# A change to a kernel

A Trainium2 kernel in raw Bass for eight cores. Each change is traced through the code before it is run; then its result is given, and at the end why.

## The inputs

From the reference program:

~~~python
kernel_name = 'mk_seq_preln_d1_jaxref_1024_f81518'
def setup_inputs(seed: int = 0):
    np.random.seed(seed)
    _w = jnp.asarray
    def _L0_attn_setup():
        import jax, jax.numpy as jnp
        import numpy as np
        EPS = 1e-08
        key = jax.random.key(seed)
        k0, k1, k2, k3 = jax.random.split(key, 4)
        B, S, D = (8, 2048, 1024)
        scale = 1.0 / np.sqrt(D)
        x = jax.random.normal(k0, (B, S, D), dtype=jnp.float32)
        Wq = jax.random.normal(k1, (D, D), dtype=jnp.float32) * scale
        Wk = jax.random.normal(k2, (D, D), dtype=jnp.float32) * scale
        Wv = jax.random.normal(k3, (D, D), dtype=jnp.float32) * scale
        return {'x': x, 'Wq': Wq, 'Wk': Wk, 'Wv': Wv}
    _L0_attn_in = _L0_attn_setup()
    def _L0_ffn_setup():
        import jax, jax.numpy as jnp
        import numpy as np
        BLOCK = 16
        _GRID = jnp.array([0.0, 0.5, 1.0, 1.5, 2.0, 3.0, 4.0, 6.0], dtype=jnp.float32)
        _MID = jnp.array([0.25, 0.75, 1.25, 1.75, 2.5, 3.5, 5.0], dtype=jnp.float32)
        def fp4_quant_dequant(x):
            shape = x.shape
            xb = x.reshape(shape[:-1] + (shape[-1] // BLOCK, BLOCK))
            scale = jnp.max(jnp.abs(xb), axis=-1, keepdims=True) / 6.0
            scale = jnp.maximum(scale, jnp.float32(1e-12))
            xn = xb / scale
            idx = jnp.searchsorted(_MID, jnp.abs(xn))
            q = _GRID[idx] * jnp.sign(xn) * scale
            return q.reshape(shape)
        def fp4_linear(x, w):
            xq = fp4_quant_dequant(x)
            wq = fp4_quant_dequant(w)
            return jnp.einsum('bsk,nk->bsn', xq, wq)
        key = jax.random.key(seed)
        k1, k2, k3, k4 = jax.random.split(key, 4)
        H, I = (1024, 2816)
        x = jax.random.normal(k1, (4, 4096, H), dtype=jnp.float32)
        w_gate = jax.random.normal(k2, (I, H), dtype=jnp.float32) * 0.02
        w_up = jax.random.normal(k3, (I, H), dtype=jnp.float32) * 0.02
        w_down = jax.random.normal(k4, (H, I), dtype=jnp.float32) * 0.02
        return {'x': x, 'w_gate': w_gate, 'w_up': w_up, 'w_down': w_down}
    _L0_ffn_in = _L0_ffn_setup()
    _d = {
        "L0_attn_x": _L0_attn_in["x"],
        "L0_attn_Wq": _L0_attn_in["Wq"],
        "L0_attn_Wk": _L0_attn_in["Wk"],
        "L0_attn_Wv": _L0_attn_in["Wv"],
        "L0_ffn_w_gate": _L0_ffn_in["w_gate"],
        "L0_ffn_w_up": _L0_ffn_in["w_up"],
        "L0_ffn_w_down": _L0_ffn_in["w_down"],
    }
    _x0 = _d["L0_attn_x"]
    _d["L0_attn_x"] = jax.random.normal(jax.random.fold_in(jax.random.key(seed), 1), (32, 2048, 1024), dtype=_x0.dtype)
    del _x0
    return _d
~~~

## The kernel

This version passes the check below. Parts that the changes do not touch are left out, as marked.

~~~python
import numpy as np
import ml_dtypes
import contextlib
import concourse.bass as bass
import concourse.mybir as mybir
from concourse.bass_utils import run_bass_kernel_spmd
dt = mybir.dt
F32, F16, I16 = dt.float32, dt.float16, dt.int16
ALU = mybir.AluOpType
ACT = mybir.ActivationFunctionType
AX = mybir.AxisListType
D = 1024
DFF = 2816
NCORES = 8
_c = np.float64(np.pi) / 512.0
PI_HI = float(np.float32(_c))
PI_LO = float(np.float32(_c - np.float64(np.float32(_c))))
SCALE_UP = 16384.0
ACT_CONSTS = [1e-8]
INV_N2 = 2.0 / 1024.0
_CONST_CACHE = {}
def host_consts():
    if _CONST_CACHE:
        return _CONST_CACHE
    e = np.arange(512, dtype=np.int64)
    f = np.concatenate([np.arange(0, 512, 2), np.arange(1, 512, 2)]).astype(np.int64)
    fc = np.concatenate([f, [512]])
    mc = ((256 - np.outer(e, fc) + 512) % 1024) - 512
    ms = ((-np.outer(e, f[1:]) + 512) % 1024) - 512
    mc[mc == -512] = 0
    ms[ms == -512] = 0
    MF = np.concatenate([mc, ms], axis=1).astype(np.int16)
    t = np.arange(128)
    U = ((t[:, None] <= t[None, :]) * (2.0 / 1024.0)).astype(np.float16)
    _CONST_CACHE.update(MF=MF, U=U, IDENT=np.eye(128, dtype=np.float16))
    return _CONST_CACHE
def build(nb, seq):
    NT = nb * (seq // 128)
    NCH = seq // 128
    rows = nb * seq
    nc = bass.Bass("TRN2", target_bir_lowering=False)
    h_x = nc.dram_tensor("x", [rows, D], F32, kind="ExternalInput").ap()
    h_wq = nc.dram_tensor("wq", [D, D], F32, kind="ExternalInput").ap()
    h_wk = nc.dram_tensor("wk", [D, D], F32, kind="ExternalInput").ap()
    h_wv = nc.dram_tensor("wv", [D, D], F32, kind="ExternalInput").ap()
    h_wg = nc.dram_tensor("wg", [DFF, D], F32, kind="ExternalInput").ap()
    h_wu = nc.dram_tensor("wu", [DFF, D], F32, kind="ExternalInput").ap()
    h_wd = nc.dram_tensor("wd", [D, DFF], F32, kind="ExternalInput").ap()
    h_mf = nc.dram_tensor("mf", [D // 2, D], I16, kind="ExternalInput").ap()
    h_u = nc.dram_tensor("u", [128, 128], F16, kind="ExternalInput").ap()
    h_id = nc.dram_tensor("ident", [128, 128], F16, kind="ExternalInput").ap()
    h_out = nc.dram_tensor("out", [rows, D], F32, kind="ExternalOutput").ap()
    h_x2 = nc.dram_tensor("x2spill", [rows, D], F32, kind="Internal").ap()
    h_wuT = nc.dram_tensor("wuT", [128, 8 * DFF], F16, kind="Internal").ap()
    h_wdT = nc.dram_tensor("wdT", [128, 22 * D], F16, kind="Internal").ap()
    es = contextlib.ExitStack()
    SB = lambda n, s, d=F32: es.enter_context(nc.sbuf_tensor(n, s, d))
    SEM = lambda n: es.enter_context(nc.semaphore(n))
    cpool = SB("cpool", [128, len(ACT_CONSTS)])
    for i, v in enumerate(ACT_CONSTS):
        nc.const_aps.register(F32, v, cpool[:, i:i + 1])
    u16 = SB("u16", [128, 128], F16)
    r16 = SB("r16", [128, 128], F16)
    id16 = SB("id16", [128, 128], F16)
    mhalf = SB("mhalf", [128, 1])
    NXA = 7
    NQ = 2
    lsum = [SB(f"lsum_{r}", [128, 1]) for r in range(2)]
    lneg = [SB(f"lneg_{r}", [128, 1]) for r in range(2)]
    lsq = [SB(f"lsq_{r}", [128, 1]) for r in range(2)]
    vtmp = SB("vtmp", [128, 1])
    rsn = SB("rsn", [128, 1])
    nmn = SB("nmn", [128, NXA])
    rp1 = SB("rp1", [128, NXA])
    qbm = SB("qbm", [128, 64])
    qinv = SB("qinv", [128, 64])
    qsd = [SB(f"qsd_{r}", [128, 64]) for r in range(2)]
    st2 = [SB(f"st2_{r}", [128, 12]) for r in range(2)]
    mv2 = [SB(f"mv2_{r}", [128, 2]) for r in range(2)]
    ve2 = [SB(f"ve2_{r}", [128, 1]) for r in range(2)]
    rs2 = [SB(f"rs2_{r}", [128, 1]) for r in range(2)]
    nm2 = [SB(f"nm2_{r}", [128, 1]) for r in range(2)]
    xbm = SB("xbm", [128, 64])
    xsd = SB("xsd", [128, 64])
    xiv = SB("xiv", [128, 64])
    hbm, hsd, hiv = qbm, qsd[0], qinv
    P0, P1, PSD = [es.enter_context(nc.psum_tensor(n, [128, D], F32)) for n in ("ps0", "ps1", "psd")]
    PST = [es.enter_context(nc.psum_tensor(f"pst{i}", [128, D], F16)) for i in range(2)]
    with contextlib.ExitStack() as scope1:
        S1 = lambda n, s, d=F32: scope1.enter_context(nc.sbuf_tensor(n, s, d))
        F16b = S1("f16b", [128, 4 * D], F16)
        We = [S1("we_0", [128, 4 * D], F16)]
        Wo = [S1("wo_0", [128, 4 * D], F16)]
        wf = [S1(f"wf_{i}", [128, 2, D]) for i in range(2)]
        qnp = S1("qnp", [128, D], F16)
    WgT = SB("wgT", [128, 8 * DFF], F16)
    with contextlib.ExitStack() as scopeA:
        SA = lambda n, s, d=F32: scopeA.enter_context(nc.sbuf_tensor(n, s, d))
        G16 = {k: SA(f"g16_{k}", [128, 8 * D], F16) for k in "kqv"}
        A16 = SA("a16", [128, 8 * 512], F16)
        with contextlib.ExitStack() as scopeW:
            wf.append(scopeW.enter_context(nc.sbuf_tensor("wf_2", [128, 2, D], F32)))
        x_last = SA(f"x_{NXA - 1}", [128, D])
        xpad = SA("xpad", [128, D])
        x_sb = [SA(f"x_{i}", [128, D]) for i in range(NXA - 1)] + [x_last]
        xln = [SA(f"xln_{r}", [128, D], F16) for r in range(2)]
        xlnT = [SA(f"xlnT_{r}", [128, 8, 128], F16) for r in range(2)]
        fkq = [SA(f"fkq_{r}", [128, 2, D], F16) for r in range(2)]
        qraw = [SA(f"qraw_{i}", [128, D]) for i in range(2)]
        qn = SA("qn", [128, D], F16)
        q16 = [SA(f"q16_{i}", [128, D], F16) for i in range(2)]
        qT = [SA(f"qT_{i}", [128, 8, 128], F16) for i in range(2)]
        with contextlib.ExitStack() as scopeP:
            SP_ = lambda n, s, d=F32: scopeP.enter_context(nc.sbuf_tensor(n, s, d))
            We.append(SP_("we_1", [128, 4 * D], F16))
            Wo.append(SP_("wo_1", [128, 4 * D], F16))
# ... lines 117 to 121 left out
        kq = [SA(f"kq_{r}", [128, 2, D], F16) for r in range(2)]
        z_s = [SA(f"z_{r}", [128, D], F16) for r in range(2)]
        zx = SA("zx", [128, D], F16)
        wx = SA("wx", [128, D], F16)
        w_s = [SA(f"w_{r}", [128, D], F16) for r in range(2)]
        wT = [SA(f"wT_{r}", [128, 8, 128], F16) for r in range(2)]
    SB2 = SB
    WuT = SB2("wuT_sb", [128, 8 * DFF], F16)
    WdT = SB2("wdT_sb", [128, 22 * D], F16)
    NX = 5
    xr = [SB2(f"xr_{i}", [128, D]) for i in range(1, NX)]
    xr = [SB2("xr_0", [128, D])] + xr
    xf = SB2("xf", [128, D])
    xn = SB2("xn", [128, D], F16)
    xq = [SB2(f"xq_{r}", [128, D], F16) for r in range(2)]
    xqT = [SB2(f"xqT_{r}", [128, 8, 128], F16) for r in range(2)]
    sil = [SB2(f"sil_{i}", [128, 512]) for i in range(3)]
    hf = [SB2(f"hf_{m}", [128, 1024]) for m in range(3)]
    hn = SB2("hn", [128, 1024], F16)
    hq = [SB2(f"hq_{m}", [128, 1024], F16) for m in range(2)]
    hqT = [SB2(f"hqT_{r}", [128, 22, 128], F16) for r in range(2)]
    JCH = [(o, min(512, DFF - o)) for o in range(0, DFF, 512)]
    SEC = [(0, 1024), (1024, 1024), (2048, 768)]
    NJ = len(JCH)
    jobs = [("u", i, 0, D) for i in range(22)] + [("g", i, 0, D) for i in range(22)]
    for i in range(8):
        for off in range(0, DFF, D):
            jobs.append(("d", i, off, min(D, DFF - off)))
    NW = len(jobs)
    h_wsrc = {"g": h_wg, "u": h_wu, "d": h_wd}
    NQST = [sum(1 for j in range(r, NW, 2) if jobs[j][0] != "g") for r in range(2)]
    NPRE = 8
    def jobs_of(i):
        if i < 0:
            return list(range(NPRE))
        return [NPRE + i] if NPRE + i < NW else []
    PRO = NT - 3
    assert NW - NPRE <= PRO - 1
    s_const, s_u, s_ang, s_sin = map(SEM, ("const", "u", "ang", "sin"))
    s_mf = [SEM(f"mf{i}") for i in range(4)]
    s_wf = [SEM(f"wf{i}") for i in range(3)]
    s_we, s_wo, s_gpe, s_g, s_r16 = map(SEM, ("we", "wo", "gpe", "g", "r16"))
    s_id, s_tr, s_te = map(SEM, ("idl", "tr", "te"))
    s_a = SEM("a")
    s_x = [SEM(f"xld{i}") for i in range(NXA)]
    s_st = [SEM(f"st{i}") for i in range(NXA)]
    s_ls, s_ln, s_lq, s_rs, s_xln = map(SEM, ("ls", "ln", "lq", "rs", "xln"))
    s_k, s_q, s_v, s_cu, s_cr, s_inv = map(SEM, ("k", "q", "v", "cu", "cr", "inv"))
    s_ek, s_eq, s_ev, s_sq, s_ua, s_ch = map(SEM, ("ek", "eq", "ev", "sq", "ua", "ch"))
    s_un, s_z, s_w, s_x2 = map(SEM, ("un", "z", "w", "x2"))
    s_qld = [SEM("qld0"), SEM("qld1")]
    s_qz = SEM("qz")
    s_qs = SEM("qs")
    s_qst = [SEM("qst0"), SEM("qst1")]
    s_wu = [SEM(f"wu{j}") for j in range(NJ)]
    s_wd = [SEM(f"wd{m}") for m in range(3)]
    s_xr = [SEM(f"xr{i}") for i in range(NX)]
    s_bn2, s_rs2, s_xf = map(SEM, ("bn2", "rs2", "xf"))
    s_xqz = SEM("xqz")
    s_gu, s_sil, s_h, s_hqz = map(SEM, ("gu", "sil", "h", "hqz"))
    s_dn, s_res = map(SEM, ("dn", "res"))
    s_out = [SEM(f"out{i}") for i in range(NX)]
    def b3(ap):
        return ap.rearrange("p (b k) -> p b k", k=16)
    def bc(ap, n):
        return ap.unsqueeze(2).broadcast_to((128, n, 16))
    def by_half(ap):
        return ap.rearrange("p (h g f) -> p g h f", h=2, g=2)
    def PSG(n):
        return (P0, P1, PSD)[n % 3]
    def jobs_k(i):
        return {0: [0, 1], 1: [5]}.get(i, [])
    def jobs_q(i):
        return {0: [2, 3], 1: [6]}.get(i, [])
    def jobs_v(i):
        return {0: [4], 1: [7]}.get(i, []) + (jobs_of(i - 1) if i >= 1 else [])
    def flips():
        yield from (("a", ec) for ec in range(4))
        yield from (("x", t) for t in range(2))
        for i in range(NT):
            yield from (("j", j) for j in jobs_k(i))
            if i >= 2:
                yield ("w", i - 2)
            yield from (("j", j) for j in jobs_q(i))
            if 1 <= i and i + 1 < NT:
                yield ("x", i + 1)
            yield from (("j", j) for j in jobs_v(i))
            if i == NT - 1:
                yield ("fx", 0)
        yield from (("w", NT - 2), ("w", NT - 1), ("fx", 1))
        for t in range(1, NT):
            if t == 1:
                yield from (("fh", 0, 0), ("fh", 0, 1))
# ... lines 215 to 222 left out
    TN = {key: n for n, key in enumerate(flips())}
    def made(key):
        return TN[key] + 1
    def flip(pe, key, src, nblk):
        n = TN[key]
        if n >= 2:
            pe.wait_ge(s_te, n - 1)
        for b in range(nblk):
            mm = pe.transpose(PST[n % 2][:, b * 128:(b + 1) * 128],
                              src[:, b * 128:(b + 1) * 128], id16[:])
        mm.then_inc(s_tr, 1)
    def unflip(s, key, dst, nblk):
        n = TN[key]
        s.wait_ge(s_tr, n + 1)
        s.copy(dst, PST[n % 2][:, 0:nblk * 128].rearrange("p (k n) -> p k n", k=nblk)).then_inc(s_te, 1)
    QZ, QM = 6, 4
    def qnb(j):
        return qnp if j < NPRE and j % 2 == 1 else qn
    def nst(j, r):
        return sum(1 for i in range(r, j, 2) if jobs[i][0] != "g")
    def quant_a(v, src, bm, sd, iv, dst, w, sem, base):
        nbk = w // 16
        v.tensor_reduce(bm[:, 0:nbk], b3(src), AX.X, ALU.max,
                        apply_absolute_value=True).then_inc(sem, 1)
        v.wait_ge(sem, base + 1)
        v.tensor_scalar(sd[:, 0:nbk], bm[:, 0:nbk], SCALE_UP / 6.0, SCALE_UP * 1e-12,
                        ALU.mult, ALU.max).then_inc(sem, 1)
        v.wait_ge(sem, base + 2)
        v.reciprocal(iv[:, 0:nbk], sd[:, 0:nbk]).then_inc(sem, 1)
        v.wait_ge(sem, base + 3)
        v.tensor_tensor(b3(dst), b3(src), bc(iv[:, 0:nbk], nbk), ALU.mult).then_inc(sem, 1)
    def quant_bits(v, n16, sem, base):
        bits = n16.bitcast(I16)
        v.wait_ge(sem, base + 4)
        v.tensor_scalar(bits, bits, 255.0, None, ALU.add).then_inc(sem, 1)
        v.wait_ge(sem, base + 5)
        v.tensor_scalar(bits, bits, -512, None, ALU.bitwise_and).then_inc(sem, 1)
    def quant_b(v, n16, sd, dst, w, sem, base):
        nbk = w // 16
        quant_bits(v, n16, sem, base)
        v.wait_ge(sem, base + 6)
        v.tensor_tensor(b3(dst), b3(n16), bc(sd[:, 0:nbk], nbk), ALU.mult).then_inc(sem, 1)
    def row(t):
        return t * 128
    def xrload(sp, t):
        if t >= NX:
            sp.wait_ge(s_out[t % NX], 16 * (t // NX))
        sp.wait_ge(s_st[t % NXA], 16 * (t // NXA + 1))
        sp.dma_start(xr[t % NX][:], h_x2[row(t):row(t) + 128, :]).then_inc(s_xr[t % NX], 16)
    def wu_load(g, j):
        o, w = JCH[j]
        g.dma_start(WuT[:, 8 * o:8 * (o + w)], h_wuT[:, 8 * o:8 * (o + w)]).then_inc(s_wu[j], 16)
    def wd_load(g):
        for m, (o, w) in enumerate(SEC):
            g0, g1 = o // 128, (o + w) // 128
            g.dma_start(WdT[:, g0 * D:g1 * D], h_wdT[:, g0 * D:g1 * D]).then_inc(s_wd[m], 16)
    def ffn_sync(sp):
        sp.wait_ge(s_un, 2 * NT)
        for t in range(3, NT):
            xrload(sp, t)
        for i in range(NX):
            n = len(range(i, NT, NX))
            if n:
                sp.wait_ge(s_out[i], 16 * n)
    def stats2(g, t):
        r = t % 2
        g.wait_ge(s_bn2, 3 * t + 3)
        if t >= 2:
            g.wait_ge(s_xf, t - 1)
        g.tensor_scalar(ve2[r][:], mv2[r][:, 1:2], 1e-5, None, ALU.add).then_inc(s_rs2, 1)
        g.wait_ge(s_rs2, 3 * t + 1)
        g.tensor_tensor(rs2[r][:], ve2[r][:], mhalf[:], ALU.pow).then_inc(s_rs2, 1)
        g.wait_ge(s_rs2, 3 * t + 2)
        g.tensor_scalar(nm2[r][:], mv2[r][:, 0:1], rs2[r][:], -1.0, ALU.mult,
                        ALU.mult).then_inc(s_rs2, 1)
    def xstore(g, t):
        g.wait_ge(s_x2, 3 * t + 3)
        g.dma_start(h_x2[row(t):row(t) + 128, :], x_sb[t % NXA][:]).then_inc(s_st[t % NXA], 16)
    def ffn_gpsimd(g):
        def store(t):
            g.wait_ge(s_res, t + 1)
            g.dma_start(h_out[row(t):row(t) + 128, :], xr[t % NX][:]).then_inc(s_out[t % NX], 16)
        xstore(g, NT - 1)
        g.wait_ge(s_inv, NT)
        for i in range(NXA):
            g.wait_ge(s_st[i], 16 * len(range(i, NT, NXA)))
        wd_load(g)
        for t in range(NT):
            if t >= 2:
                store(t - 2)
            if t + 2 < NT:
                stats2(g, t + 2)
        store(NT - 2)
        store(NT - 1)
    def xnorm(s, t):
        s.wait_ge(s_rs2, 3 * t + 3)
        if t >= 1:
            s.wait_ge(s_xqz, 7 * (t - 1) + 4)
        else:
            s.wait_ge(s_qs, NW)
        s.activation(xf[:], xr[t % NX][:], ACT.Identity, bias=nm2[t % 2][:],
                     scale=rs2[t % 2][:]).then_inc(s_xf, 1)
    def ev_fx(s, t):
        if t >= 2:
            s.wait_ge(s_gu, NJ * (t - 1))
        elif t == 0:
            for r in range(2):
                s.wait_ge(s_qst[r], 16 * NQST[r])
        unflip(s, ("fx", t), xqT[t % 2][:], 8)
    def ev_w(s, t):
        if t >= 2:
            s.wait_ge(s_inv, t - 1)
        unflip(s, ("w", t), wT[t % 2][:], 8)
    def ffn_scalar(s):
        def silu(t, j):
            o, w = JCH[j]
            n = NJ * t + j
            s.wait_ge(s_gu, n + 1)
            if n >= 3:
                s.wait_ge(s_h, n - 2)
            elif n >= 1:
                s.wait_ge(s_z, 4 * NT - 2)
            s.activation(sil[n % 3][:, 0:w], PSF(n)[:, 0:w], ACT.Silu).then_inc(s_sil, 1)
        def ev_h(t, m):
            o, w = SEC[m]
            if t >= 2:
                s.wait_ge(s_dn, t - 1)
            unflip(s, ("fh", t, m), hqT[t % 2][:, o // 128:(o + w) // 128, :], w // 128)
# ... lines 351 to 382 left out
    def xstats(v, t):
        r = t % 2
        v.wait_ge(s_xr[t % NX], 16 * (t // NX + 1))
        if t >= 2:
            v.wait_ge(s_rs2, 3 * (t - 1))
        v.bn_stats(st2[r][:, 0:6], xr[t % NX][:, 0:512]).then_inc(s_bn2, 1)
        v.bn_stats(st2[r][:, 6:12], xr[t % NX][:, 512:1024]).then_inc(s_bn2, 1)
        v.wait_ge(s_bn2, 3 * t + 2)
        v.bn_aggr(mv2[r][:], st2[r][:]).then_inc(s_bn2, 1)
    def xquant_a(v, t):
        v.wait_ge(s_xf, t + 1)
        if t >= 1:
            v.wait_ge(s_xqz, 7 * t)
        quant_a(v, xf[:], xbm, xsd, xiv, xn[:], D, s_xqz, 7 * t)
    def xquant_b(v, t):
        if t >= 2:
            v.wait_ge(s_tr, made(("fx", t - 2)))
        elif t == 0:
            v.wait_ge(s_te, made(("j", NW - 1)))
        quant_b(v, xn[:], xsd, xq[t % 2][:], D, s_xqz, 7 * t)
    def inv_dst(t):
        return PSD if t == NT - 1 else P1
    def x2(v, t):
        i = t % NXA
        ev, od = inv_dst(t)[:, 0:512], inv_dst(t)[:, 512:1024]
        x = x_sb[i]
        x3 = x[:].rearrange("p (h n) -> p h n", h=2)
        v.wait_ge(s_inv, t + 1)
        v.wait_ge(s_xln, t + 1)
        v.wait_ge(s_rs, 4 * t + 4)
        v.scalar_tensor_tensor(x3, x3, rp1[:, i:i + 1],
                               ev.unsqueeze(1).broadcast_to((128, 2, 512)), ALU.mult,
                               ALU.add).then_inc(s_x2, 1)
        v.wait_ge(s_x2, 3 * t + 1)
        v.scalar_tensor_tensor(x[:, 0:512], x[:, 0:512], nmn[:, i:i + 1], od, ALU.add,
                               ALU.add).then_inc(s_x2, 1)
        v.scalar_tensor_tensor(x[:, 512:1024], x[:, 512:1024], nmn[:, i:i + 1], od, ALU.add,
                               ALU.subtract).then_inc(s_x2, 1)
    def hmul(v, t, j):
        o, w = JCH[j]
        n = NJ * t + j
        m = j // 2
        v.wait_ge(s_sil, n + 1)
        if t >= 1:
            v.wait_ge(s_hqz, 7 * (3 * (t - 1) + m) + 4)
        v.tensor_tensor(hf[m][:, o - 1024 * m:o - 1024 * m + w], sil[n % 3][:, 0:w],
                        PSF(n)[:, 512:512 + w], ALU.mult).then_inc(s_h, 1)
    def ffn_vector(v):
        def hquant_a(t, m):
            o, w = SEC[m]
            n = 3 * t + m
            v.wait_ge(s_h, NJ * t + 2 * m + 2)
            if n >= 1:
                v.wait_ge(s_hqz, 7 * n)
            quant_a(v, hf[m][:, 0:w], hbm, hsd, hiv, hn[:, 0:w], w, s_hqz, 7 * n)
        def hquant_b(t, m):
            o, w = SEC[m]
            n = 3 * t + m
            if n >= 2:
                t2, m2 = divmod(n - 2, 3)
                v.wait_ge(s_tr, made(("fh", t2, m2)))
            quant_b(v, hn[:, 0:w], hsd, hq[n % 2][:, 0:w], w, s_hqz, 7 * n)
        def tail(t):
            v.wait_ge(s_dn, t + 1)
            v.tensor_tensor(xr[t % NX][:], xr[t % NX][:], PSN(t)[:], ALU.add).then_inc(s_res, 1)
        x2(v, NT - 2)
        hmul(v, 0, 1)
# ... lines 450 to 486 left out
    def PSU(u):
        return (P0, PSD, P1)[u % 3]
    def PSF(n):
        t, j = divmod(n, NJ)
        return (P0, P0, P1, P0, PSD, P1)[j] if t == 0 else PSU(7 * (t - 1) + j)
    def PSN(t):
        return PSU(7 * t + 6) if t < NT - 1 else PSU(7 * (NT - 1))
    def pair_free(pe, u):
        t, j = divmod(u - 3, 7)
        if u < 3:
            pe.wait_ge(s_h, 4 + u)
        elif j < 6:
            pe.wait_ge(s_h, NJ * (t + 1) + j + 1)
        else:
            pe.wait_ge(s_res, t + 1)
    def gu(pe, t, j):
# ... lines 503 to 505 left out
        if j == 0:
            pe.wait_ge(s_te, made(("fx", t)))
        if t == 0:
            pe.wait_ge(s_wu[j], 16)
# ... lines 510 to 527 left out
    def ffn_tensor(pe):
        def down(t):
            r = t % 2
            pe.wait_ge(s_te, made(("fh", t, 2)))
            if t == 0:
                for m in range(3):
# ... lines 534 to 541 left out
        def fx(t):
            pe.wait_ge(s_xqz, 7 * t + 7)
            flip(pe, ("fx", t), xq[t % 2], 8)
        def fh(t, m):
            n = 3 * t + m
            pe.wait_ge(s_hqz, 7 * n + 7)
            flip(pe, ("fh", t, m), hq[n % 2], SEC[m][1] // 128)
# ... lines 549 to 574 left out
    def sync(sp):
        def xload(t):
            i = t % NXA
            if t >= NXA:
                sp.wait_ge(s_st[i], 16 * (t // NXA))
            sp.dma_start(x_sb[i][:], h_x[row(t):row(t) + 128, :]).then_inc(s_x[i], 16)
        def qload(j):
            m, i, off, wid = jobs[j]
            if j >= 2:
                sp.wait_ge(s_qz, QZ * (j - 2) + QM)
            sp.dma_start(qraw[j % 2][:, 0:wid],
                         h_wsrc[m][i * 128:(i + 1) * 128, off:off + wid]).then_inc(s_qld[j % 2], 16)
        def qstore(j):
            m, i, off, wid = jobs[j]
            r = j % 2
            if m == "g":
                return
            sp.wait_ge(s_te, made(("j", j)))
            if m == "u":
                o, w = JCH[i * 128 // 512]
# ... lines 595 to 603 left out
        def wload(i):
            ki, c = divmod(i, 4)
            if i >= 3:
                sp.wait_ge(s_wo, i - 2)
            src = (h_wk, h_wq, h_wv)[ki].rearrange("(h e) d -> e h d", h=2)
            sp.dma_start(wf[i % 3][:], src[c * 128:(c + 1) * 128, :, :]).then_inc(s_wf[i % 3], 16)
# ... lines 610 to 613 left out
            if i == 9:
                xload(1)
        qload(0)
        qload(1)
        xload(2)
        qload(2)
        qload(3)
        xload(3)
        for j in range(4):
            qstore(j)
            qload(j + 4)
        qstore(4)
        prev = []
        for i in range(NT + 1):
            if 1 <= i and i + 3 < NT:
                xload(i + 3)
            if i == 0:
                qload(NPRE)
                qstore(5)
                qload(NPRE + 1)
                qstore(6)
            if i == 1:
                qstore(7)
            cur = jobs_of(i)
            for j in prev:
                qstore(j)
            if i == PRO - 1:
                for r in range(2):
                    sp.wait_ge(s_qst[r], 16 * NQST[r])
                xrload(sp, 0)
            if i == NT - 1:
                sp.wait_ge(s_tr, made(("x", NT - 1)))
                xrload(sp, 1)
            if i == NT:
                sp.wait_ge(s_v, NT)
                xrload(sp, 2)
            for j in cur:
                if j + 2 < NW:
                    qload(j + 2)
            prev = cur
        ffn_sync(sp)
    def gpsimd(g):
        for i, cv in enumerate(ACT_CONSTS):
            g.memset(cpool[:, i:i + 1], cv).then_inc(s_const, 1)
        g.memset(mhalf[:], -0.5).then_inc(s_const, 1)
        g.wait_ge(s_const, len(ACT_CONSTS) + 1)
        def ln_mean(t):
            r = t % 2
            g.wait_ge(s_ls, t + 1)
            if t >= 2:
                g.wait_ge(s_rs, 4 * (t - 1))
            g.tensor_scalar(lneg[r][:], lsum[r][:], -1.0 / D, None, ALU.mult).then_inc(s_ln, 1)
        def ln_scale(t):
            i = t % NXA
            r = t % 2
            g.wait_ge(s_lq, t + 1)
            if t >= 1:
                g.wait_ge(s_xln, t)
                g.wait_ge(s_rs, 4 * t)
            g.tensor_scalar(vtmp[:], lsq[r][:], 1.0 / D, 1e-5, ALU.mult, ALU.add).then_inc(s_rs, 1)
            g.wait_ge(s_rs, 4 * t + 1)
            g.tensor_tensor(rsn[:], vtmp[:], mhalf[:], ALU.pow).then_inc(s_rs, 1)
            g.wait_ge(s_rs, 4 * t + 2)
            g.wait_ge(s_ln, t + 1)
            g.tensor_tensor(nmn[:, i:i + 1], lneg[r][:], rsn[:], ALU.mult).then_inc(s_rs, 1)
            g.tensor_scalar(rp1[:, i:i + 1], rsn[:], 1.0, None, ALU.add).then_inc(s_rs, 1)
        def usum(t):
            g.wait_ge(s_sq, t + 1)
            g.tensor_tensor(uu[:, :, 1:512], uu[:, :, 1:512], uu[:, :, 513:1024],
                            ALU.add).then_inc(s_ua, 1)
        def wq_scale(j):
            m, i, off, wid = jobs[j]
            nbk = wid // 16
            g.wait_ge(s_qz, QZ * j + QZ)
            if j >= 2:
                g.wait_ge(s_tr, made(("j", j - 2)))
            g.tensor_tensor(b3(q16[j % 2][:, 0:wid]), b3(qnb(j)[:, 0:wid]),
                            bc(qsd[j % 2][:, 0:nbk], nbk), ALU.mult).then_inc(s_qs, 1)
        def normx(t):
            g.wait_ge(s_rs, 4 * t + 3)
            g.tensor_scalar(xln[t % 2][:], x_sb[t % NXA][:], rsn[:],
                            nmn[:, t % NXA:t % NXA + 1], ALU.mult, ALU.add).then_inc(s_xln, 1)
        for t in range(2):
            ln_mean(t)
            ln_scale(t)
            normx(t)
        for j in range(5):
            wq_scale(j)
        for i in range(NT + 2):
            if 1 <= i and i + 1 < NT:
                normx(i + 1)
            if i >= 3:
                xstore(g, i - 3)
            if i + 2 < NT:
                ln_mean(i + 2)
            if i == NT - 1:
                g.wait_ge(s_k, NT)
                wu_load(g, 0)
                wu_load(g, 1)
                g.wait_ge(s_q, NT)
                wu_load(g, 2)
                wu_load(g, 3)
            if i < NT:
                usum(i)
            if i + 2 < NT:
                ln_scale(i + 2)
            if i == 0:
                for j in range(5, NPRE):
                    wq_scale(j)
            for j in jobs_of(i):
                wq_scale(j)
            if i == PRO:
                stats2(g, 0)
            if i == NT - 1:
                stats2(g, 1)
            if i == NT:
                g.wait_ge(s_v, NT)
                wu_load(g, 4)
                wu_load(g, 5)
        ffn_gpsimd(g)
    def scalar(s):
        def lnsum(t):
            r = t % 2
            s.wait_ge(s_x[t % NXA], 16 * (t // NXA + 1))
            if t >= 2:
                s.wait_ge(s_tr, made(("x", t - 2)))
                s.wait_ge(s_ln, t - 1)
            s.activation(xln[r][:], x_sb[t % NXA][:], ACT.Identity,
                         accum_out=lsum[r][:]).then_inc(s_ls, 1)
        def lnsq(t):
            r = t % 2
            s.wait_ge(s_ln, t + 1)
            s.wait_ge(s_ls, t + 1)
            if t >= 2:
                s.wait_ge(s_rs, 4 * (t - 1))
            s.activation(xln[r][:], x_sb[t % NXA][:], ACT.Square, bias=lneg[r][:],
                         accum_out=lsq[r][:]).then_inc(s_lq, 1)
        def evac_g(n):
            s.wait_ge(s_gpe, n + 1)
            kn, dc = "kqv"[n // 8], n % 8
            s.copy(by_half(G16[kn][:, dc * D:(dc + 1) * D]),
                   PSG(n)[:].rearrange("p (g h f) -> p g h f", g=2, h=2)).then_inc(s_g, 1)
        for ec in range(4):
            s.dma_start(mfs[ec][:], h_mf[ec * 128:(ec + 1) * 128, :]).then_inc(s_mf[ec], 16)
        s.wait_ge(s_const, len(ACT_CONSTS) + 1)
        for ec in range(4):
            s.wait_ge(s_ang, 2 * ec + 2)
            s.activation(F16b[:, ec * D:(ec + 1) * D], angb[ec % 2][:], ACT.Sin).then_inc(s_sin, 1)
        for n in range(24):
            evac_g(n)
            if n == 11:
                lnsum(0)
            if n == 12:
                lnsq(0)
            if n == 13:
                lnsum(1)
            if n == 14:
                lnsq(1)
            if n == 7:
                for ec in range(4):
                    unflip(s, ("a", ec), A16[:].rearrange("p (k n) -> p k n", k=8)
                           [:, :, ec * 128:(ec + 1) * 128], 8)
        s.wait_ge(s_g, 24)
        def ev_x(t):
            if t >= 2:
                s.wait_ge(s_v, t - 1)
            unflip(s, ("x", t), xlnT[t % 2][:], 8)
        def ev_j(j):
            m, i, off, wid = jobs[j]
            r = j % 2
            if m == "g":
                dst = WgT[:].rearrange("p (k n) -> p k n", k=8)[:, :, i * 128:(i + 1) * 128]
            else:
                if nst(j, r) > 0:
                    s.wait_ge(s_qst[r], 16 * nst(j, r))
                dst = qT[r][:, 0:wid // 128, :]
            unflip(s, ("j", j), dst, wid // 128)
        ev_x(0)
        ev_x(1)
        for i in range(NT):
            r = i % 2
            s.wait_ge(s_k, i + 1)
            if i >= 2:
                s.wait_ge(s_un, 2 * (i - 1))
            s.copy(fkq[r][:, 0, :], P0[:]).then_inc(s_ek, 1)
            for j in jobs_k(i):
                ev_j(j)
            if i >= 2:
                ev_w(s, i - 2)
            if i + 2 < NT:
                lnsum(i + 2)
            s.wait_ge(s_q, i + 1)
            s.copy(fkq[r][:, 1, :], P1[:]).then_inc(s_eq, 1)
            for j in jobs_q(i):
                ev_j(j)
            if 1 <= i and i + 1 < NT:
                ev_x(i + 1)
            s.wait_ge(s_ek, i + 1)
            s.wait_ge(s_eq, i + 1)
            if i >= 1:
                s.wait_ge(s_ch, 4 * i)
            s.activation(uu[:], fkq[r][:], ACT.Square).then_inc(s_sq, 1)
            if i + 2 < NT:
                lnsq(i + 2)
            s.wait_ge(s_v, i + 1)
            if i >= 2:
                s.wait_ge(s_z, 4 * (i - 1))
            s.copy(fv[r][:], P0[:]).then_inc(s_ev, 1)
            u = uu[:, :, 0:513]
            s.wait_ge(s_ua, i + 1)
            s.activation(u, u, ACT.Ln).then_inc(s_ch, 1)
            s.wait_ge(s_ch, 4 * i + 1)
            s.activation(u, u, ACT.Exp, scale=0.5).then_inc(s_ch, 1)
            s.wait_ge(s_ch, 4 * i + 2)
            s.activation(u, u, ACT.Ln, bias=1e-8, scale=1.0).then_inc(s_ch, 1)
            s.wait_ge(s_ch, 4 * i + 3)
            if i >= 1:
                s.wait_ge(s_un, 2 * i)
            s.activation(nn[:, :, 0:513], u, ACT.Exp, scale=-1.0).then_inc(s_ch, 1)
            for j in jobs_v(i):
                ev_j(j)
            if i == NT - 1:
                ev_fx(s, 0)
            if i == PRO:
                xnorm(s, 0)
        xnorm(s, 1)
        ffn_scalar(s)
    def vector(v):
        def wfold(i):
            ki, c = divmod(i, 4)
            r = ki % 2
            v.wait_ge(s_wf[i % 3], 16 * (i // 3 + 1))
            if ki == 2:
                v.wait_ge(s_gpe, 8)
            v.tensor_tensor(We[r][:, c * D:(c + 1) * D], wf[i % 3][:, 0, :], wf[i % 3][:, 1, :],
                            ALU.add).then_inc(s_we, 1)
            v.tensor_tensor(Wo[r][:, c * D:(c + 1) * D], wf[i % 3][:, 0, :], wf[i % 3][:, 1, :],
                            ALU.subtract).then_inc(s_wo, 1)
        v.wait_ge(s_u, 16)
        v.tensor_scalar(r16[:], u16[:], -1.0, INV_N2, ALU.mult, ALU.add).then_inc(s_r16, 1)
        for ec in range(4):
            r = ec % 2
            v.wait_ge(s_mf[ec], 16)
            if ec >= 2:
                v.wait_ge(s_sin, ec - 1)
            v.tensor_scalar(angb[r][:], mfs[ec][:], PI_HI, None, ALU.mult).then_inc(s_ang, 1)
            v.wait_ge(s_ang, 2 * ec + 1)
            v.scalar_tensor_tensor(angb[r][:], mfs[ec][:], PI_LO, angb[r][:], ALU.mult,
                                   ALU.add).then_inc(s_ang, 1)
            wfold(ec)
        def wq_a(j):
            m, i, off, wid = jobs[j]
            nbk = wid // 16
            src, sd, iv, dst = qraw[j % 2][:, 0:wid], qsd[j % 2], qinv, qnb(j)[:, 0:wid]
            v.wait_ge(s_qld[j % 2], 16 * (j // 2 + 1))
            if j >= 1:
                v.wait_ge(s_qz, QZ * j)
            if j >= NPRE:
                v.wait_ge(s_qs, j)
            elif j >= 2:
                v.wait_ge(s_qs, j - 1)
            v.tensor_reduce(qbm[:, 0:nbk], b3(src), AX.X, ALU.max,
                            apply_absolute_value=True).then_inc(s_qz, 1)
            v.wait_ge(s_qz, QZ * j + 1)
            v.tensor_scalar(sd[:, 0:nbk], qbm[:, 0:nbk], SCALE_UP / 6.0, SCALE_UP * 1e-12,
                            ALU.mult, ALU.max).then_inc(s_qz, 1)
            v.wait_ge(s_qz, QZ * j + 2)
            v.reciprocal(iv[:, 0:nbk], sd[:, 0:nbk]).then_inc(s_qz, 1)
            v.wait_ge(s_qz, QZ * j + 3)
            v.tensor_tensor(b3(dst), b3(src), bc(iv[:, 0:nbk], nbk), ALU.mult).then_inc(s_qz, 1)
        def wq_b(j):
            m, i, off, wid = jobs[j]
            bits = qnb(j)[:, 0:wid].bitcast(I16)
            v.wait_ge(s_qz, QZ * j + QM)
            v.tensor_scalar(bits, bits, 255.0, None, ALU.add).then_inc(s_qz, 1)
            v.wait_ge(s_qz, QZ * j + QM + 1)
            v.tensor_scalar(bits, bits, -512, None, ALU.bitwise_and).then_inc(s_qz, 1)
        for i in range(4, 12):
            wfold(i)
        v.wait_ge(s_te, made(("a", 3)))
        A3 = A16[:].rearrange("p (k n) -> p k n", k=8)
        v.tensor_scalar(A3[0:1, 0:8:4, :], A3[0:1, 0:8:4, :], 0.5, None, ALU.mult).then_inc(s_a, 1)
        for j in range(NPRE):
            wq_a(j)
            wq_b(j)
        def unit(t):
            r = t % 2
            v.wait_ge(s_ch, 4 * t + 4)
            if t >= 2:
                v.wait_ge(s_w, 4 * (t - 1))
            v.tensor_tensor(kq[r][:, :, 0:513], fkq[r][:, :, 0:513], nn[:, :, 0:513],
                            ALU.mult).then_inc(s_un, 1)
            v.tensor_tensor(kq[r][:, :, 513:1024], fkq[r][:, :, 513:1024], nn[:, :, 1:512],
                            ALU.mult).then_inc(s_un, 1)
        def half2(ap):
            return ap.rearrange("p (h f) -> p h f", h=2)
        def zmul(t):
            r = t % 2
            k_, f_, z_ = kq[r][:, 0, :], fv[r][:], z_s[r]
            v.wait_ge(s_ev, t + 1)
            v.wait_ge(s_un, 2 * t + 2)
            if t >= 1:
                v.wait_ge(s_z, 4 * t)
            if t >= 2:
                if (t - 2) % NCH == NCH - 1:
                    v.wait_ge(s_cu, t - 1)
                else:
                    v.wait_ge(s_cr, (t - 2) - (t - 2) // NCH + 1)
            v.tensor_tensor(z_[:], k_, f_, ALU.mult).then_inc(s_z, 1)
            v.tensor_tensor(half2(zx[:]), half2(k_), half2(f_)[:, ::-1, :], ALU.mult).then_inc(s_z, 1)
            v.wait_ge(s_z, 4 * t + 1)
            v.tensor_tensor(z_[:, 1:512], z_[:, 1:512], z_[:, 513:1024], ALU.subtract).then_inc(s_z, 1)
            v.wait_ge(s_z, 4 * t + 3)
            v.tensor_tensor(z_[:, 513:1024], zx[:, 1:512], zx[:, 513:1024], ALU.add).then_inc(s_z, 1)
        def wmul(t):
            r = t % 2
            q_, w_ = kq[r][:, 1, :], w_s[r]
            v.wait_ge(s_cu, t + 1)
            if t >= 1:
                v.wait_ge(s_w, 4 * t)
            if t >= 2:
                v.wait_ge(s_tr, made(("w", t - 2)))
            v.tensor_tensor(w_[:], PSD[:], q_, ALU.mult).then_inc(s_w, 1)
            v.tensor_tensor(half2(wx[:]), half2(PSD[:])[:, ::-1, :], half2(q_), ALU.mult).then_inc(s_w, 1)
            v.wait_ge(s_w, 4 * t + 1)
            v.tensor_tensor(w_[:, 1:512], w_[:, 1:512], w_[:, 513:1024], ALU.add).then_inc(s_w, 1)
            v.wait_ge(s_w, 4 * t + 3)
            v.tensor_tensor(w_[:, 513:1024], wx[:, 1:512], wx[:, 513:1024],
                            ALU.subtract).then_inc(s_w, 1)
        for i in range(NT + 1):
            if i >= 3:
                x2(v, i - 3)
            if i >= 1:
                unit(i - 1)
                zmul(i - 1)
            if i == NT:
                hmul(v, 0, 0)
            js = jobs_of(i)
            for j in js:
                wq_a(j)
            if i == PRO + 1:
                xquant_a(v, 0)
            if i >= 1:
                wmul(i - 1)
            for j in js:
                wq_b(j)
            if i == PRO:
                xstats(v, 0)
            if i == PRO + 1:
                xquant_b(v, 0)
            if i == NT - 1:
                xstats(v, 1)
        ffn_vector(v)
    def tensor(pe):
        def fold(ki, c, dc, dst):
            we, wo = We[ki % 2], Wo[ki % 2]
            table = by_half(F16b[:, c * D:(c + 1) * D])
            pe.matmul(dst[:, 0:512], we[:, c * D + dc * 128:c * D + (dc + 1) * 128],
                      table[:, 0], start=(c == 0), stop=(c == 3))
            return pe.matmul(dst[:, 512:1024], wo[:, c * D + dc * 128:c * D + (dc + 1) * 128],
                             table[:, 1], start=(c == 0), stop=(c == 3))
        for ki in range(2):
            for dc in range(8):
                n = 8 * ki + dc
                if n >= 3:
                    pe.wait_ge(s_g, n - 2)
                for c in range(4):
                    if dc == 0:
                        pe.wait_ge(s_wo, 4 * ki + c + 1)
                        if ki == 0:
                            pe.wait_ge(s_sin, c + 1)
                    mm = fold(ki, c, dc, PSG(n))
                mm.then_inc(s_gpe, 1)
            if ki == 0:
                pe.wait_ge(s_id, 16)
                for ec in range(4):
                    pe.wait_ge(s_sin, ec + 1)
                    flip(pe, ("a", ec), F16b[:, ec * D:(ec + 1) * D], 8)
        for c in range(4):
# ... lines 993 to 1004 left out
        def fx_row(t):
            pe.wait_ge(s_xln, t + 1)
            flip(pe, ("x", t), xln[t % 2], 8)
        def fw(t):
            pe.wait_ge(s_w, 4 * t + 4)
            flip(pe, ("w", t), w_s[t % 2], 8)
        def fj(j):
            pe.wait_ge(s_qs, j + 1)
            flip(pe, ("j", j), q16[j % 2], jobs[j][3] // 128)
        def proj(t, kn, dst, sem):
            r = t % 2
            for kk in range(8):
                for hh in range(2):
                    mm = pe.matmul(
                        dst[:, hh * 512:(hh + 1) * 512], xlnT[r][:, kk, :],
                        G16[kn][:, kk * D + hh * 512: kk * D + (hh + 1) * 512],
                        start=(kk == 0), stop=(kk == 7))
            mm.then_inc(sem, 1)
        def cum(t):
            c = t % NCH
            r = t % 2
            pe.wait_ge(s_z, 4 * t + 4)
            if c == 0 and t >= 1:
                pe.wait_ge(s_w, 4 * t - 2)
            for hh in range(2):
                mm = pe.matmul(PSD[:, hh * 512:(hh + 1) * 512], u16[:],
                               z_s[r][:, hh * 512:(hh + 1) * 512],
                               start=(c == 0), stop=True, skip_group_check=True)
            mm.then_inc(s_cu, 1)
        def carry(t):
            c = t % NCH
            r = t % 2
            if c == NCH - 1:
                return
            pe.wait_ge(s_w, 4 * t + 2)
            for hh in range(2):
                mm = pe.matmul(PSD[:, hh * 512:(hh + 1) * 512], r16[:],
                               z_s[r][:, hh * 512:(hh + 1) * 512],
                               start=False, stop=True, skip_group_check=True)
            mm.then_inc(s_cr, 1)
        def inverse(t):
            r = t % 2
            pe.wait_ge(s_te, made(("w", t)))
            dst = inv_dst(t)
            for hh, blocks in enumerate(((0, 1, 4, 5), (2, 3, 6, 7))):
                for kk in blocks:
                    mm = pe.matmul(dst[:, hh * 512:(hh + 1) * 512], wT[r][:, kk, :],
                                   A16[:, kk * 512:(kk + 1) * 512],
                                   start=(kk == blocks[0]), stop=(kk == blocks[3]))
            mm.then_inc(s_inv, 1)
# ... lines 1055 to 1059 left out
        for i in range(NT):
            pe.wait_ge(s_te, made(("x", i)))
            if i >= 1:
                pe.wait_ge(s_ev, i)
# ... lines 1064 to 1109 left out
def kernel(L0_attn_x, L0_attn_Wq, L0_attn_Wk, L0_attn_Wv,
           L0_ffn_w_gate, L0_ffn_w_up, L0_ffn_w_down):
    x = np.ascontiguousarray(np.asarray(L0_attn_x, dtype=np.float32))
    B, S, _ = x.shape
# ... lines 1114 to 1136 left out
~~~

## The check

Each version is built for the chip and then run in the instruction-level simulator with its race detector on. The run must end, and the outputs must be finite and agree with the reference within bounds. A version can fail by a data race, a semaphore race, a deadlock, NaN or inf, wrong values, a read of memory that it has not written, or a refusal by the build. The simulator fills memory that was never written with NaN and refuses most reads of bytes that still belong to an earlier tile.

## Change 1, to the kernel above

~~~diff
--- before.py
+++ after.py
@@ -65,9 +65,8 @@
     mhalf = SB("mhalf", [128, 1])
     NXA = 7
     NQ = 2
-    lsum = [SB(f"lsum_{r}", [128, 1]) for r in range(2)]
-    lneg = [SB(f"lneg_{r}", [128, 1]) for r in range(2)]
-    lsq = [SB(f"lsq_{r}", [128, 1]) for r in range(2)]
+    stats = SB("stats", [128, 12])
+    mv = SB("mv", [128, 2])
     vtmp = SB("vtmp", [128, 1])
     rsn = SB("rsn", [128, 1])
     nmn = SB("nmn", [128, NXA])
@@ -165,7 +164,7 @@
     s_a = SEM("a")
     s_x = [SEM(f"xld{i}") for i in range(NXA)]
     s_st = [SEM(f"st{i}") for i in range(NXA)]
-    s_ls, s_ln, s_lq, s_rs, s_xln = map(SEM, ("ls", "ln", "lq", "rs", "xln"))
+    s_bn, s_rs, s_xln = map(SEM, ("bn", "rs", "xln"))
     s_k, s_q, s_v, s_cu, s_cr, s_inv = map(SEM, ("k", "q", "v", "cu", "cr", "inv"))
     s_ek, s_eq, s_ev, s_sq, s_ua, s_ch = map(SEM, ("ek", "eq", "ev", "sq", "ua", "ch"))
     s_un, s_z, s_w, s_x2 = map(SEM, ("un", "z", "w", "x2"))
@@ -657,25 +656,18 @@
             g.memset(cpool[:, i:i + 1], cv).then_inc(s_const, 1)
         g.memset(mhalf[:], -0.5).then_inc(s_const, 1)
         g.wait_ge(s_const, len(ACT_CONSTS) + 1)
-        def ln_mean(t):
-            r = t % 2
-            g.wait_ge(s_ls, t + 1)
-            if t >= 2:
-                g.wait_ge(s_rs, 4 * (t - 1))
-            g.tensor_scalar(lneg[r][:], lsum[r][:], -1.0 / D, None, ALU.mult).then_inc(s_ln, 1)
         def ln_scale(t):
             i = t % NXA
-            r = t % 2
-            g.wait_ge(s_lq, t + 1)
+            g.wait_ge(s_bn, 3 * t + 3)
             if t >= 1:
                 g.wait_ge(s_xln, t)
                 g.wait_ge(s_rs, 4 * t)
-            g.tensor_scalar(vtmp[:], lsq[r][:], 1.0 / D, 1e-5, ALU.mult, ALU.add).then_inc(s_rs, 1)
+            g.tensor_scalar(vtmp[:], mv[:, 1:2], 1e-5, None, ALU.add).then_inc(s_rs, 1)
             g.wait_ge(s_rs, 4 * t + 1)
             g.tensor_tensor(rsn[:], vtmp[:], mhalf[:], ALU.pow).then_inc(s_rs, 1)
             g.wait_ge(s_rs, 4 * t + 2)
-            g.wait_ge(s_ln, t + 1)
-            g.tensor_tensor(nmn[:, i:i + 1], lneg[r][:], rsn[:], ALU.mult).then_inc(s_rs, 1)
+            g.tensor_scalar(nmn[:, i:i + 1], mv[:, 0:1], rsn[:], -1.0, ALU.mult,
+                            ALU.mult).then_inc(s_rs, 1)
             g.tensor_scalar(rp1[:, i:i + 1], rsn[:], 1.0, None, ALU.add).then_inc(s_rs, 1)
         def usum(t):
             g.wait_ge(s_sq, t + 1)
@@ -691,10 +683,11 @@
                             bc(qsd[j % 2][:, 0:nbk], nbk), ALU.mult).then_inc(s_qs, 1)
         def normx(t):
             g.wait_ge(s_rs, 4 * t + 3)
+            if t >= 2:
+                g.wait_ge(s_tr, made(("x", t - 2)))
             g.tensor_scalar(xln[t % 2][:], x_sb[t % NXA][:], rsn[:],
                             nmn[:, t % NXA:t % NXA + 1], ALU.mult, ALU.add).then_inc(s_xln, 1)
         for t in range(2):
-            ln_mean(t)
             ln_scale(t)
             normx(t)
         for j in range(5):
@@ -704,8 +697,6 @@
                 normx(i + 1)
             if i >= 3:
                 xstore(g, i - 3)
-            if i + 2 < NT:
-                ln_mean(i + 2)
             if i == NT - 1:
                 g.wait_ge(s_k, NT)
                 wu_load(g, 0)
@@ -715,11 +706,11 @@
                 wu_load(g, 3)
             if i < NT:
                 usum(i)
-            if i + 2 < NT:
-                ln_scale(i + 2)
             if i == 0:
                 for j in range(5, NPRE):
                     wq_scale(j)
+            if i + 2 < NT:
+                ln_scale(i + 2)
             for j in jobs_of(i):
                 wq_scale(j)
             if i == PRO:
@@ -732,22 +723,6 @@
                 wu_load(g, 5)
         ffn_gpsimd(g)
     def scalar(s):
-        def lnsum(t):
-            r = t % 2
-            s.wait_ge(s_x[t % NXA], 16 * (t // NXA + 1))
-            if t >= 2:
-                s.wait_ge(s_tr, made(("x", t - 2)))
-                s.wait_ge(s_ln, t - 1)
-            s.activation(xln[r][:], x_sb[t % NXA][:], ACT.Identity,
-                         accum_out=lsum[r][:]).then_inc(s_ls, 1)
-        def lnsq(t):
-            r = t % 2
-            s.wait_ge(s_ln, t + 1)
-            s.wait_ge(s_ls, t + 1)
-            if t >= 2:
-                s.wait_ge(s_rs, 4 * (t - 1))
-            s.activation(xln[r][:], x_sb[t % NXA][:], ACT.Square, bias=lneg[r][:],
-                         accum_out=lsq[r][:]).then_inc(s_lq, 1)
         def evac_g(n):
             s.wait_ge(s_gpe, n + 1)
             kn, dc = "kqv"[n // 8], n % 8
@@ -761,14 +736,6 @@
             s.activation(F16b[:, ec * D:(ec + 1) * D], angb[ec % 2][:], ACT.Sin).then_inc(s_sin, 1)
         for n in range(24):
             evac_g(n)
-            if n == 11:
-                lnsum(0)
-            if n == 12:
-                lnsq(0)
-            if n == 13:
-                lnsum(1)
-            if n == 14:
-                lnsq(1)
             if n == 7:
                 for ec in range(4):
                     unflip(s, ("a", ec), A16[:].rearrange("p (k n) -> p k n", k=8)
@@ -800,8 +767,6 @@
                 ev_j(j)
             if i >= 2:
                 ev_w(s, i - 2)
-            if i + 2 < NT:
-                lnsum(i + 2)
             s.wait_ge(s_q, i + 1)
             s.copy(fkq[r][:, 1, :], P1[:]).then_inc(s_eq, 1)
             for j in jobs_q(i):
@@ -813,8 +778,6 @@
             if i >= 1:
                 s.wait_ge(s_ch, 4 * i)
             s.activation(uu[:], fkq[r][:], ACT.Square).then_inc(s_sq, 1)
-            if i + 2 < NT:
-                lnsq(i + 2)
             s.wait_ge(s_v, i + 1)
             if i >= 2:
                 s.wait_ge(s_z, 4 * (i - 1))
@@ -888,8 +851,21 @@
             v.tensor_scalar(bits, bits, 255.0, None, ALU.add).then_inc(s_qz, 1)
             v.wait_ge(s_qz, QZ * j + QM + 1)
             v.tensor_scalar(bits, bits, -512, None, ALU.bitwise_and).then_inc(s_qz, 1)
+        def lnstat(t):
+            i = t % NXA
+            v.wait_ge(s_x[i], 16 * (t // NXA + 1))
+            if t >= 1:
+                v.wait_ge(s_rs, 4 * t)
+            v.bn_stats(stats[:, 0:6], x_sb[i][:, 0:512]).then_inc(s_bn, 1)
+            v.bn_stats(stats[:, 6:12], x_sb[i][:, 512:1024]).then_inc(s_bn, 1)
+            v.wait_ge(s_bn, 3 * t + 2)
+            v.bn_aggr(mv[:], stats[:]).then_inc(s_bn, 1)
         for i in range(4, 12):
             wfold(i)
+            if i == 8:
+                lnstat(0)
+            if i == 10:
+                lnstat(1)
         v.wait_ge(s_te, made(("a", 3)))
         A3 = A16[:].rearrange("p (k n) -> p k n", k=8)
         v.tensor_scalar(A3[0:1, 0:8:4, :], A3[0:1, 0:8:4, :], 0.5, None, ALU.mult).then_inc(s_a, 1)
@@ -943,6 +919,8 @@
         for i in range(NT + 1):
             if i >= 3:
                 x2(v, i - 3)
+            if i + 2 < NT:
+                lnstat(i + 2)
             if i >= 1:
                 unit(i - 1)
                 zmul(i - 1)
~~~

### Trace

1. The hunks in order.
 a. Allocation: six [128,1] tiles (lsum, lneg, lsq) go; single-copy `stats` [128,12] and `mv` [128,2] arrive.
 b. Semaphores: `s_ls`, `s_ln`, `s_lq` go; `s_bn` arrives.
 c. GpSimd: `ln_mean` goes; `ln_scale` waits on `s_bn` and reads `mv`.
 d. `normx` gains a wait on `s_tr` for t >= 2.
 e. GpSimd order: the `ln_mean` calls go; `ln_scale(i + 2)` moves behind `wq_scale(5..7)`.
 f. ScalarE: `lnsum`, `lnsq` and their calls go, from the prologue and the loop.
 g. VectorE: `lnstat` arrives, called after `wfold(8)`, after `wfold(10)`, and in the loop before `unit`.

2. Space and layout. Six floats become fourteen: 24 bytes become 56 per partition, growth of 32 unpadded. The full total cannot be formed, since lines 117 to 121 are left out. Both tiles sit before all the scopes, so everything after them moves by one amount and the overlays keep their relative places.

3. Values. `bn_stats` covers columns 0:512 and 512:1024, equal counts, and `bn_aggr` gives mean and variance in `mv[:, 0:1]` and `mv[:, 1:2]`. That is the layout `stats2` uses on `mv2`. `vtmp = var + 1e-5`, `rsn = vtmp^-0.5`, `nmn = mean * rsn * -1`. The old code had lneg = -sum/D and nmn = lneg * rsn, and lsq/D was the centred second moment. The numbers agree. All operands are F32 in SBUF, so GpSimd may read them.

4. Is `stats` safe with one copy? `lnstat(t)` writes both halves, then `v.wait_ge(s_bn, 3 * t + 2)` before `bn_aggr` reads. For t = 0 that is 2, for t = 1 it is 5, for t = 9 it is 29. Only VectorE increments `s_bn`, three per row. The overwrite for row t comes after `v.wait_ge(s_rs, 4 * t)`, which needs all four GpSimd steps of row t-1; those began after `g.wait_ge(s_bn, 3 * t + 3)` for row t-1, so its `bn_aggr` had completed. Closed.

5. Is `mv` safe with one copy? GpSimd reads it in the `vtmp` and `nmn` instructions, increments 1 and 3 of the row's four. `bn_aggr(t)` follows `s_rs >= 4t`, the total of rows 0 to t-1 (4, 8, 36 for t = 1, 2, 9), so both reads of row t-1 have completed. No later row can add to `s_rs`, because `ln_scale(t)` waits for `s_bn` at 3t+3. Closed.

6. GpSimd scratch. The Trainium skill's GPSIMD page warns that consecutive Pool instructions are no barrier. `vtmp` to `rsn` is crossed by `g.wait_ge(s_rs, 4 * t + 1)`, `rsn` to `nmn` and `rp1` by `4 * t + 2`, and `normx` waits for `4 * t + 3` before it reads `nmn`. The reuse of `vtmp` and `rsn` is held by `s_rs >= 4t` and `s_xln >= t`. Columns `nmn[:, i]` and `rp1[:, i]` were last read by `x2(t-7)`. The path is `s_x2`, `xstore`, `s_st`, `xload(t)`, `s_x`, `lnstat(t)`, `s_bn`, `ln_scale(t)`. Closed.

7. What did the removed ScalarE waits protect? `lnsum` waited for the flip of row t-2 before it wrote `xln[r]`, and `normx` inherited that. Now `normx(t)` is the only writer, and it waits itself: `g.wait_ge(s_tr, made(("x", t - 2)))`. Row 2 waits for row 0's flip, which needs only `normx(0)`; row NT-1 waits for row NT-3's. Keys ("x", 0) to ("x", NT-1) exist in the printed part of `flips`. `x_sb` arrival was seen through `s_x` on ScalarE; now it is seen through `lnstat` and `s_bn`. The in-place `x2(t)` waits for `s_rs >= 4t+4` and `s_xln >= t+1`, after every new read. `xr_1` starts at 90112 bytes past `WgT`, where `xln` lies; its load waits for `made(("x", NT - 1))`, so the overlay is also covered. ScalarE's other writes (`fkq`, `uu`, `fv`, `xlnT`) have their own waits on `s_un`, `s_ch`, `s_z`, `s_v`. Closed.

8. Prologue deadlock? `lnstat(0)` follows `wfold(8)`. The line that calls `xload(0)` is left out, but even `wload(11)` needs only `s_wo >= 9`, met by `wfold(8)`, so no printed wait in that loop can hold the load back. `xload(1)` follows `wload(9)`, needing `s_wo >= 7`. `lnstat(1)` needs `s_rs >= 4`, from `ln_scale(0)`, which GpSimd runs right after its memsets. Closed.

9. First loop trips. `lnstat(2)` stands after VectorE's eight weight jobs. `wq_a(7)` needs `s_qs >= 6`, so `wq_scale(5)`. In the old GpSimd order `ln_scale(2)` would stand ahead of `wq_scale(5)` and wait for `s_bn` = 9: a cycle. The moved block removes it. Does the move create another? `wq_scale(7)` needs the flip of job 5, made in PE's trip 1; the PE lines there are left out. But VectorE's trip 0 contains `wq_a(8)`, which waits for `s_qs >= 8`, so `wq_scale(7)` already had to finish before `unit(0)` in trip 1. That flip therefore cannot depend on `unit(0)` or anything behind it. `lnstat(3)` in trip 1 needs `s_rs >= 12`, from `ln_scale(2)`, next on GpSimd after `wq_scale(7)`; its waits are `s_bn` 9 (trip 0), `s_xln` 2 and `s_rs` 8 from the prologue. Closed.

10. A middle trip, i = 10. `lnstat(12)` needs `s_rs >= 48`: `ln_scale(11)` in GpSimd's trip 9, after `normx(10)`, `xstore(6)` and `usum(9)`. `usum(9)` needs ScalarE's `Square` of trip 9, and `unit(9)`, next on VectorE, needs still later ScalarE work of that trip. `xstore(6)` needs `x2(6)` from VectorE's trip 9. `ln_scale(11)` needs `lnstat(11)`, trip 9. The load of row 12 is issued in sync's trip 9; its `s_st` wait is for `xstore(5)`, GpSimd's trip 8. Sync's earlier `qload(18)` needs `wq_a(16)`, trip 8, and `qstore(15)` needs ScalarE's trip 8. All point backwards.

11. Last trip: `lnstat(NT-1)` is at i = NT-3, `ln_scale(NT-1)` in GpSimd's trip NT-3, `normx(NT-1)` in trip NT-2. Counts end at `s_bn` = 3 NT and `s_rs` = 4 NT, which `x2(NT-1)` needs. No printed line still uses `s_ls`, `s_ln`, `s_lq` or the removed tiles.

12. Weighing. No fault was found. The riskiest access is the write of the single `mv` by `bn_aggr(t)` against GpSimd's two reads for row t-1, closed by `v.wait_ge(s_rs, 4 * t)`; the riskiest order is `ln_scale(2)` against the weight jobs, closed by its new place. The remaining doubt is in left-out PE and sync lines. The forecast is a pass.

Verdict before the run: it passes the check (chance of passing: 90 in 100).

### Result

The version passed the check. It also gave the right result on a Trainium2 chip.

## Why change 1 passed

A near version deadlocked:

~~~text
DeadlockException: Deadlock detected!
simulate(): machine quiescent with 5 timeline(s) still parked — deadlock:
  Core 0: PL waits for DVE, DVE waits for PL.
  Core 0: PL is stuck at I-653 (EventSemaphore, just before kernel.py:665): bn (Sem134) is 6 and must be >= 9. DVE I-6695 (BNStats, kernel.py:859) would add 1, but comes 14 instructions after I-6681, where DVE is stuck; 185 more instructions would add to it.
  Core 0: DVE is stuck at I-6681 (EventSemaphore, just before kernel.py:838): qs (Sem156) is 5 and must be >= 6. PL I-664 (TensorTensor, kernel.py:682) would add 1, but comes 11 instructions after I-653, where PL is stuck; 62 more instructions would add to it.
[cut]
~~~

From that version to this one:

~~~diff
--- before.py
+++ after.py
@@ -707,9 +707,9 @@
             if i < NT:
                 usum(i)
-            if i + 2 < NT:
-                ln_scale(i + 2)
             if i == 0:
                 for j in range(5, NPRE):
                     wq_scale(j)
+            if i + 2 < NT:
+                ln_scale(i + 2)
             for j in jobs_of(i):
                 wq_scale(j)
~~~

It holds because GpSimd reaches `ln_scale(2)` only after `wq_scale(5)` to `wq_scale(7)`. VectorE finishes all eight jobs of `for j in range(NPRE):` before its trip 0, and only in that trip runs `lnstat(2)`, the source of the ninth `s_bn` count. Inside that job loop `wq_a(7)` waits `v.wait_ge(s_qs, j - 1)`, that is 6, which needs `wq_scale(5)`.

The near version differs only in placing `ln_scale(i + 2)` ahead of that block. Its message shows the resulting cycle. GpSimd (PL) is parked with `bn` at 6, the three counts each of rows 0 and 1, and needs 9. VectorE (DVE) is parked with `qs` at 5, from `wq_scale(0)` to `wq_scale(4)`, and needs 6. The BNStats I-6695 that would raise `bn` lies behind I-6681 on VectorE, and the TensorTensor I-664 that would raise `qs` lies behind I-653 on GpSimd.

The deciding rule comes from the code and the message: each engine is stuck at its own wait, and the increment the other needs stands later in its program. The single `mv` and `stats` are safe through `v.wait_ge(s_rs, 4 * t)`.

The trace in hindsight. The forecast was right. Step 9 decided it: it named the cycle between `s_bn` = 9 and `s_qs >= 6` before the message showed it, and found that the moved block removes it.

Step 7 has one false statement: row 0's flip "needs only `normx(0)`". In `flip`, key ("x", 0) has n = 4, so it also waits `pe.wait_ge(s_te, n - 1)`, which is 3; ScalarE's unflips of the "a" keys supply that, so nothing changes.

Steps 7, 8 and 9 leaned in part on left-out lines of `sync` and `tensor`. The pass settles the doubts about `xload(0)` and the flip of job 5 for the simulator; the right result on the chip is a separate confirmation.

To carry over. When a statistic moves to another engine's queue, list what that engine must finish before it can produce it, and check that the consumer does not wait for it ahead of work those earlier instructions need; do this for the first trip, where prologue jobs are still being handed back and forth.
